# A change to a kernel

A Trainium2 kernel in raw Bass. Each change is traced through the code before it is run; then its result is given, and at the end why.

## The inputs

From the reference program:

~~~python
kernel_name = 'mk_decoder_postln_d2_seqx_r4_847a3f'
~~~

The reference program's inputs, by name, type and shape:

~~~text
x: float32 [16, 128, 512]
ctx_512: float32 [16, 128, 128]
L0_attn_wq: float32 [512, 512]
L0_attn_bq: float32 [512]
L0_attn_wk: float32 [128, 512]
L0_attn_bk: float32 [128]
L0_attn_wv: float32 [128, 512]
L0_attn_bv: float32 [128]
L0_attn_wo: float32 [512, 512]
L0_attn_bo: float32 [512]
L0_xattn_Wq: float32 [2048, 512]
L0_xattn_w_kc_q: float32 [16, 128, 384]
L0_xattn_w_kc_kv: float32 [16, 128, 128]
L0_xattn_W_qr: float32 [16, 384, 64]
L0_xattn_W_kr: float32 [16, 128, 64]
L0_xattn_Wo: float32 [512, 2048]
L0_ffn_w1: float32 [1408, 512]
L0_ffn_w2: float32 [1408, 512]
L0_ffn_w3: float32 [512, 1408]
L1_attn_Wqkv: float32 [512, 1536]
L1_attn_bqkv: float32 [1536]
L1_attn_Wout: float32 [512, 512]
L1_attn_bout: float32 [512]
L1_attn_slopes: float32 [16]
L1_xattn_Wq: float32 [512, 512]
L1_xattn_Wkv_expand: float32 [1024, 128]
L1_xattn_Wout: float32 [512, 512]
L1_ffn_gate_weight: float32 [8, 512]
L1_ffn_gate_up_weights: float32 [8, 704, 512]
L1_ffn_down_weights: float32 [8, 512, 352]
L1_ffn_shared_gate_up: float32 [1408, 512]
L1_ffn_shared_down: float32 [512, 704]
~~~

## The kernel

This version passes the check below. Parts that the changes do not touch are left out, as marked.

~~~python
import concourse.bass as bass
from concourse import mybir
from contextlib import ExitStack
F32 = mybir.dt.float32
F32R = mybir.dt.float32r
U32 = mybir.dt.uint32
ALU = mybir.AluOpType
ACT = mybir.ActivationFunctionType
AX = mybir.AxisListType.X
P = 128
B = 16
DM = 512
C = DM // P
GT = 4
G = B // GT
N = GT * P
H = 16
D = DM // H
KV = 4
XH = 16
XR = 64
XQ = 384
# ... lines 23 to 30 stand in the diff
NE = E + 2
FT = [128, 128, 96]
EPS = 1e-5
class Shared:
    pass
class Stats:
    def __init__(self, sb, i):
        self.six, self.mv = sb(f"six{i}", [P, 6]), sb(f"mv{i}", [P, 2])
        self.ve, self.rs, self.spare = sb(f"ve{i}", [P, 1]), sb(f"rs{i}", [P, 1]), sb(f"spare{i}", [P, 2])
class Transposer:
    def __init__(self, S, xth, xtl, sem):
        self.S, self.xth, self.xtl = S, xth, xtl
        self.full, self.hi, self.lo = sem("xt_full"), sem("xt_hi"), sem("xt_lo")
    def on_pe(self, pe):
        S = self.S
# ... lines 46 to 54 left out
    def on_dve(self, dve, t):
        dve.wait_ge(self.hi, t + 1)
        cols = slice(t * P, (t + 1) * P)
        dve.tensor_tensor(self.xtl[:, :, cols], four(self.S.bank[t % 2]), f32(self.xth[:, :, cols]),
                          ALU.subtract).then_inc(self.lo, 1)
class Chain:
    def __init__(self, eng, sem):
        self.eng, self.sem, self.base, self.k = eng, sem, 0, 0
# ... lines 63 to 66 left out
    def link(self, ins):
        self.eng.wait_ge(self.sem, self.mark(ins))
# ... lines 69 to 72 left out
def products(pe, out, wh, wl, xh, xl, first, last, **kw):
    pe.matmul(out, wh, xh, start=first, stop=False, **kw)
    pe.matmul(out, wh, xl, start=False, stop=False, **kw)
    return pe.matmul(out, wl, xh, start=False, stop=last, **kw)
class Phase:
    def __init__(self, nc, name):
        self.nc, self.name, self.ctx, self.sems = nc, name, ExitStack(), []
    def __enter__(self):
        return self
    def sb(self, name, shape, dt=F32):
        return self.ctx.enter_context(self.nc.sbuf_tensor(f"{self.name}_{name}", shape, dt))
    def sem(self, name):
        self.sems.append(self.ctx.enter_context(self.nc.semaphore(f"{self.name}_{name}")))
        return self.sems[-1]
# ... lines 87 to 94 left out
def four(bank):
    return bank[:, :].rearrange("p (c n) -> p c n", n=P)
def f32(ap):
    return ap.bitcast(F32)
def norm_stats(dve, ch, row, st, S):
    dve.tensor_copy(st.spare[:, 0:1], S.mhalf[:, :])
    ch.link(dve.bn_stats(out=st.six[:, :], in_=row))
    dve.tensor_copy(st.spare[:, 1:2], S.mhalf[:, :])
    ch.link(dve.bn_aggr(out=st.mv[:, :], in_=st.six[:, :]))
    return dve.tensor_scalar(st.ve[:, :], st.mv[:, 1:2], EPS, None, ALU.add)
def attention_phase(nc, S, kind, w):
# ... lines 106 to 112 left out
    with Phase(nc, kind) as phase:
        sb, sem = phase.sb, phase.sem
        xgh, xgl = sb("xgh", [P, C, N], F32R), sb("xgl", [P, C, N], F32R)
# ... lines 116 to 124 left out
        if soft:
            pr = sb("pr", [P, 2, 8, P])
            nb = sb("nb", [P, 2, 8])
            sums, rec = sb("sums", [P, 2, H]), sb("rec", [P, 2, H])
# ... lines 129 to 156 left out
        x_in = [sem(f"x_in{g}") for g in range(G)]
# ... lines 158 to 217 left out
        def tokens(b):
            return slice((b % GT) * P, (b % GT + 1) * P)
# ... lines 220 to 274 left out
            def split(p):
                src, hi, lo = pieces[p]
                n = src.shape[1] * src.shape[2]
                if kind == "gqa" and p < 2:
                    act.wait_ge(ws_rope, p + 1)
                else:
                    act.wait_ge(ws_in[p % 2], 16 * (p // 2 + 1))
                act.activation(flat(hi), ws[p % 2][:, 0:n], ACT.Copy).then_inc(ws_hi, 1)
# ... lines 283 to 367 left out
            def split(p):
                src, hi, lo = pieces[p]
                n = src.shape[1] * src.shape[2]
                if kind == "gqa" and p < 2:
                    rotate(p)
                dve.wait_ge(ws_hi, p + 1)
                dve.wait_ge(ws_in[p % 2], 16 * (p // 2 + 1))
                dve.tensor_tensor(flat(lo), ws[p % 2][:, 0:n], f32(flat(hi)), ALU.subtract).then_inc(ws_lo, 1)
# ... lines 376 to 559 left out
def latent_phase(nc, S, w):
    T = XH // 2
    GB = 2
    NG = B // GB
    NT = GB * P
    CB = DM + 3 * P + 3 * XR + P + DM
    with Phase(nc, "latent") as phase:
        sb, sem = phase.sb, phase.sem
# ... lines 568 to 574 left out
        xgh, xgl = sb("xgh", [P, C, NT], F32R), sb("xgl", [P, C, NT], F32R)
# ... lines 576 to 579 left out
        nb, sums, rec = sb("nb", [P, 8]), sb("sums", [P, 8]), sb("rec", [P, 8])
# ... lines 581 to 600 left out
        first = heads(0)[1:] + folds(0, 1) + heads(0)[:1] + folds(2) + ks(0, 0, 1, 2, 3) + folds(3) + qs(0, 0) + folds(4, 5, 6, 7) + qs(0, 1)
# ... lines 602 to 649 left out
        ys = {b: k + 1 for k, b in enumerate(e[1] for e in plan if e[0] == "y")}
# ... lines 651 to 799 left out
        def _(pe):
            for e in plan:
# ... lines 802 to 845 left out
                elif what == "S":
# ... lines 847 to 855 left out
                    for j in range(4):
                        for x in range(2):
                            rows = slice(XR * x, XR * (x + 1))
# ... lines 859 to 877 left out
                elif what in ("out0", "out1"):
# ... lines 879 to 884 left out
                    for j in range(4):
                        cols = slice(j * P, (j + 1) * P)
# ... lines 887 to 893 left out
def ternary_ffn_phase(nc, S, w):
    J = NF0
    with Phase(nc, "ternary") as phase:
        sb, sem = phase.sb, phase.sem
        xth, xtl = sb("xth", [P, C, B * P], F32R), sb("xtl", [P, C, B * P], F32R)
        RB = 3
        raw = sb("raw", [P, RB, 3, DM])
# ... lines 901 to 903 left out
        sg, hf = sb("sg", [P, 2, N]), sb("hf", [P, 2, N])
        hh, hl = sb("hh", [P, 2, N], F32R), sb("hl", [P, 2, N], F32R)
        st = [Stats(sb, i) for i in range(GT)]
        gate, up, yb = S.bank[0:2], S.bank[2:4], S.bank[4:8]
        raw_in = [sem(f"raw_in{b}") for b in range(RB)]
        summed, total, thr_done = sem("summed"), sem("total"), sem("thr_done")
        below_done, quant = sem("below_done"), sem("quant")
        gate_full, up_full, sig_done = sem("gate_full"), sem("up_full"), sem("sig_done")
        hf_done, hh_done, hl_done = sem("hf_done"), sem("hh_done"), sem("hl_done")
        down_done, y_free = sem("down_done"), sem("y_free")
# ... lines 914 to 943 left out
        def _(act):
            for t in range(B):
                xt.on_act(act, t)
            def body(g, first):
                for j in range(J + 1):
                    if j < J:
                        act.wait_ge(gate_full, g * J + (j + 1))
                        if j >= 2:
                            act.wait_ge(hf_done, g * J + (j - 1))
                        act.activation(sg[:, j % 2, :], gate[j % 2][:, :], ACT.Sigmoid).then_inc(sig_done, 1)
                    if j >= 1:
                        act.wait_ge(hf_done, g * J + j)
                        if j >= 3:
                            act.wait_ge(down_done, g * (J * GT) + (j - 2) * GT)
                        act.activation(hh[:, (j - 1) % 2, :], hf[:, (j - 1) % 2, :], ACT.Copy).then_inc(hh_done, 1)
            over_tokens(act, body)
        @block.vector
        def _(dve):
# ... lines 962 to 986 left out
            def body(g, first):
# ... lines 988 to 1018 left out
        def _(pe):
# ... lines 1020 to 1024 left out
            def body(g, first):
                toks = bass.ds(g * N, N)
                def ups(dst, m, j):
                    if first:
                        pe.wait_ge(quant, 3 * j + m + 1)
                    for c in range(C):
                        for n, x in enumerate((xth, xtl)):
                            a = pe.matmul(dst[:, :], wq[:, j, m, c * P:(c + 1) * P], x[:, c, toks],
                                          start=c == 0 and n == 0, stop=c == C - 1 and n == 1)
                    return a
                def down(j):
                    pe.wait_ge(hl_done, g * J + (j + 1))
                    if first:
                        pe.wait_ge(quant, 3 * j + 3)
                    for i in range(GT):
                        for n, h in enumerate((hh, hl)):
                            a = pe.matmul(yb[i][:, :], h[:, j % 2, i * P:(i + 1) * P], wq[:, j, 2, :],
                                          start=j == 0 and n == 0, stop=j == J - 1 and n == 1)
                        a.then_inc(down_done, 1)
                for j in range(J):
                    if j >= 2:
                        pe.wait_ge(sig_done, g * J + (j - 1))
                    ups(gate[j % 2], 0, j).then_inc(gate_full, 1)
                    if j >= 2:
                        pe.wait_ge(hf_done, g * J + (j - 1))
                    if j >= 2:
                        down(j - 2)
                    ups(up[j % 2], 1, j).then_inc(up_full, 1)
                down(J - 2)
                down(J - 1)
            over_tokens(pe, body)
        blocks.close()
def shared_ffn_phase(nc, S, w):
    WU, WD = 2 * F1 * C, len(FT) * DM
    WE = WU + WD
    J = len(FT)
# ... lines 1061 to 1067 stand in the diff
        gw = sb("gw", [P, C, E])
        gwh, gwl = (t[:, 0, 0:C * P].rearrange("p (c n) -> p c n", c=C) for t in (hh, hl))
# ... lines 1070 to 1084 stand in the diff
        diff_done, ex_done, router_chain = sem("diff_done"), sem("ex_done"), sem("router_chain")
        gate_full, up_full, sig_done = sem("gate_full"), sem("up_full"), sem("sig_done")
        hf_done, hh_done, hl_done = sem("hf_done"), sem("hh_done"), sem("hl_done")
        down_done, y_free = sem("down_done"), sem("y_free")
        blocks = ExitStack()
        block = blocks.enter_context(nc.Block())
        xt = Transposer(S, xth, xtl, sem)
# ... lines 1092 to 1095 left out
        def over_experts(eng, body):
            for s in range(2):
                body(s, s == 1)
        @block.sync
        def _(sp):
            sp.dma_start(gw[:, :, :], w["router"]).then_inc(gw_in, 16)
            sp.dma_start(route[:, :], w["route"]).then_inc(route_in, 16)
# ... lines 1103 to 1108 stand in the diff
            for t in range(B):
                for k in range(2):
                    at = bass.IndirectOffsetOnAxis(ap=S.pos[:, k * B + t:k * B + t + 1], axis=0)
# ... lines 1112 to 1123 stand in the diff
            act.wait_ge(gw_zero, 2)
            act.activation(gwh[:, :, 0:E], gw[:, :, :], ACT.Copy).then_inc(gw_hi, 1)
            for t in range(B):
                xt.on_act(act, t)
            act.wait_ge(raw_in, 16)
            act.activation(weh[:, 0, :], raw[:, :], ACT.Copy).then_inc(w_hi, 1)
# ... lines 1130 to 1139 stand in the diff
                    t = m * Q
                    for q in range(Q + 1):
                        if q >= 1:
                            act.wait_ge(hf_done, t + (2 * Q * s + q))
                            if q >= 3:
                                act.wait_ge(down_done, t * GT + GT * (2 * Q * s + q - 2))
                            b, r = (q - 1) % 2, FT[(q - 1) % J]
                            act.activation(hh[0:r, b, :], hf[0:r, b, :], ACT.Copy).then_inc(hh_done, 1)
                        if q < Q:
                            act.wait_ge(gate_full, t + (2 * Q * s + q + 1))
                            if q >= 2:
                                act.wait_ge(hf_done, t + (2 * Q * s + q - 1))
                            r = FT[q % J]
                            act.activation(sg[0:r, q % 2, :], gate[q % 2][0:r, :], ACT.Silu).then_inc(sig_done, 1)
            over_experts(act, body)
        @block.vector
        def _(dve):
            rc = Chain(dve, router_chain)
# ... lines 1158 to 1183 left out
            for dst, k in ((eq, 0), (lg, 1)):
                rc.link(dve.tensor_tensor(dst[:, :, :], io, b8(ixf[:, :, k]), ALU.is_equal))
            dve.tensor_scalar(before[:, :], S.dist[:, :], 0.0, None, ALU.is_gt)
            rc.link(dve.tensor_tensor(given[:, :, :], eq[:, :, :], lg[:, :, :], ALU.add))
            dve.tensor_copy(S.score[:, :], m8[:, :, 0:2])
            dve.tensor_reduce(count[:, :], given[:, :, :].rearrange("p t e -> p e t"), AX, ALU.add).then_inc(given_done, 1)
# ... lines 1190 to 1205 stand in the diff
            for k, own in ((0, eq), (1, lg)):
                a = dve.tensor_tensor(own[:, :, :], own[:, :, :], slot[:, :, :], ALU.mult)
            rc.link(a)
            for k, own in ((0, eq), (1, lg)):
                a = dve.tensor_reduce(posf[:, k, :], own[:, :, :], AX, ALU.add)
            rc.link(a)
            dve.tensor_copy(S.pos[:, :], posf[:, :, :].rearrange("p k t -> p (k t)")).then_inc(slots_done, 1)
            rc.link(dve.tensor_tensor(end[:, :], start[:, :], tiles[:, :], ALU.add))
# ... lines 1214 to 1222 stand in the diff
                with dve.Fori(0, G // 2) as m:
                    t = m * Q
                    def sums(gg):
                        if s == 0:
                            dve.wait_ge(scattered, m * (2 * 16 * 2 * GT) + (gg + 1) * 16 * 2 * GT)
                        for i in range(GT):
                            row = S.X[:, bass.ds(m * (2 * GT) + (gg * GT + i), 1), :].rearrange("p a n -> p (a n)")
                            dve.wait_ge(down_done, t * GT + GT * (2 * Q * s) + (gg * J * GT + (J - 1) * GT + i + 1))
                            dve.tensor_tensor(row, row, yb[i][:, :], ALU.add).then_inc(y_free, 1)
                    for q in range(Q + 1):
                        if q >= 1:
                            b, r = (q - 1) % 2, FT[(q - 1) % J]
                            dve.wait_ge(hh_done, t + (2 * Q * s + q))
                            dve.tensor_tensor(hl[0:r, b, :], hf[0:r, b, :], f32(hh[0:r, b, :]),
                                              ALU.subtract).then_inc(hl_done, 1)
# ... lines 1238 to 1251 left out
        def _(pe):
# ... lines 1253 to 1261 left out
            for g in range(G):
                if g >= 2:
                    pe.wait_ge(rt_copied, g - 1)
                cols = slice(g * N, (g + 1) * N)
# ... lines 1266 to 1279 left out
            def ups(dst, s, col, r, toks):
                for c in range(C):
                    m = products(pe, dst[0:r, :], up_w(weh, s, c, col, r), up_w(wel, s, c, col, r),
                                 xth[:, c, toks], xtl[:, c, toks], c == 0, c == C - 1)
                return m
            def body(s, last):
                with pe.Fori(0, G // 2) as m:
                    pe.wait_ge(w_lo, s + 1)
                    t = m * Q
                    def down(q):
                        j, r = q % J, FT[q % J]
                        pe.wait_ge(hl_done, t + (2 * Q * s + q + 1))
                        if j == 0 and q:
                            pe.wait_ge(y_free, m * (2 * GT) + (B * s + (q // J) * GT))
                        for i in range(GT):
                            cols = slice(i * P, (i + 1) * P)
                            ins = products(pe, yb[i][:, :], hh[0:r, q % 2, cols], hl[0:r, q % 2, cols],
                                           down_w(weh, s, j), down_w(wel, s, j), j == 0, j == J - 1)
                            ins.then_inc(down_done, 1)
                    for q in range(Q):
                        j = q % J
                        toks = bass.ds(m * (2 * N) + (q // J) * N, N)
                        if q >= 2:
                            pe.wait_ge(sig_done, t + (2 * Q * s + q - 1))
                        ups(gate[q % 2], s, j * P, FT[j], toks).then_inc(gate_full, 1)
                        if q >= 2:
                            pe.wait_ge(hf_done, t + (2 * Q * s + q - 1))
                        ups(up[q % 2], s, F1 + j * P, FT[j], toks).then_inc(up_full, 1)
                        if q >= 1:
                            down(q - 1)
                    down(Q - 1)
            over_experts(pe, body)
        blocks.close()
def expert_ffn_phase(nc, S, w):
# ... lines 1314 to 1384 stand in the diff
                pool.wait_ge(ve_done, t + 1)
                if t >= 2:
                    pool.wait_ge(x_done, t - 1)
                pool.tensor_tensor(out=st[t % 2].rs[:, :], in0=st[t % 2].ve[:, :], in1=S.mhalf[:, :],
# ... lines 1389 to 1450 stand in the diff
                               bias=shift[:, t % 2:t % 2 + 1]).then_inc(x_done, 1)
# ... lines 1452 to 1493 stand in the diff
                    dve.wait_ge(x_done, t - 1)
                dve.scalar_tensor_tensor(out=shift[:, t % 2:t % 2 + 1], in0=st[t % 2].mv[:, 0:1], scalar=-1.0,
                                         in1=st[t % 2].rs[:, :], op0=ALU.mult, op1=ALU.mult).then_inc(shift_done, 1)
# ... lines 1497 to 1506 stand in the diff
                dve.wait_ge(yg_used, 2 * t + 2)
                norm_stats(dve, ch, S.X[:, t, :], st[t % 2], S).then_inc(ve_done, 1)
# ... lines 1509 to 1563 stand in the diff
        S = Shared()
        def sb(n, shape, dt=F32):
            return ctx.enter_context(nc.sbuf_tensor(n, shape, dt))
        S.psum = ctx.enter_context(nc.psum_tensor("banks", [P, 8, N], F32))
        S.bank = [S.psum[:, i, :] for i in range(8)]
        S.X = sb("X", [P, B, DM])
# ... lines 1570 to 1585 stand in the diff
            @block.sync
            def _(sp):
                for dst, src in tables:
                    sp.dma_start(dst[:, :], src).then_inc(loaded, 16)
                sp.wait_ge(loaded, 16 * len(tables))
            @block.vector
# ... lines 1592 to 1597 left out
        if phases >= 2:
            latent_phase(nc, S, a["latent"])
        if phases >= 3:
            ternary_ffn_phase(nc, S, a["ternary"])
        if phases >= 4:
            attention_phase(nc, S, "decay", a["attn1"])
# ... lines 1604 to 1612 stand in the diff
            with nc.Block() as block:
                dbg = ctx.enter_context(nc.semaphore("dbg"))
                @block.sync
                def _(sp):
                    sp.dma_start(S.out_dram, S.X[:, :, :]).then_inc(dbg, 16)
                    sp.wait_ge(dbg, 16)
def layouts(i):
# ... lines 1620 to 1622 left out
    def rows(t):
        return np.ascontiguousarray(np.broadcast_to(t.reshape(1, -1), (P, t.size)))
    def cols(*ts):
# ... lines 1626 to 1649 left out
    up = [lay(i[f"L0_ffn_{k}"].T).reshape(P, C, NF0, P).transpose(0, 2, 1, 3).reshape(P, NF0, DM) for k in ("w1", "w2")]
    o["ternary.w"] = np.stack(up + [lay(i["L0_ffn_w3"].T)], 2)
    gu, dn = i["L1_ffn_gate_up_weights"], i["L1_ffn_down_weights"]
    sg, sd = i["L1_ffn_shared_gate_up"].reshape(2, 2, F1, DM), i["L1_ffn_shared_down"].reshape(DM, 2, F1)
# ... lines 1654 to 1662 left out
def tables():
# ... lines 1664 to 1667 left out
    def rope(pos, inv, repeat):
# ... lines 1669 to 1671 left out
        sn[:, :e.shape[1] // 2] *= -1
        return np.stack([np.cos(e), sn])
    r = rope(np.arange(H), inv, False)
    q = r.reshape(2, KV, H // KV, D).transpose(0, 2, 1, 3).reshape(2, DM)
    qk = np.concatenate([q, r[:, :KV].reshape(2, P)], 1)
    cols = np.concatenate([qk.reshape(2, 5, P), np.zeros((2, 3, P), f)], 1).transpose(2, 0, 1)
# ... lines 1678 to 1685 stand in the diff
         "kv_rope": rope(t, invk, True).transpose(1, 0, 2)}
    return {k: np.ascontiguousarray(v.astype(f)) for k, v in o.items()}
def kernel(**inputs):
    import concourse.bacc as bacc
    import numpy as np
    from concourse.bass_utils import run_bass_kernel_spmd
# ... lines 1692 to 1701 left out
~~~

## The check

Each version is built for the chip and then run in the instruction-level simulator with its race detector on. The run must end, and the outputs must be finite and agree with the reference within bounds. A version can fail by a data race, a semaphore race, a deadlock, NaN or inf, wrong values, a read of memory that it has not written, or a refusal by the build. The simulator fills memory that was never written with NaN and refuses most reads of bytes that still belong to an earlier tile.

## Change 1, to the kernel above

~~~diff
--- before.py
+++ after.py
@@ -23,8 +23,8 @@
 F0 = 1408
 NF0 = F0 // P
 E = 8
-ST = 2
-SN = ST * P
+SN = P
+MOST = B * P // SN
 TILES = (2 * B * P - E) // SN + E
 SLOTS = TILES * SN
 F1 = 352
@@ -1061,7 +1061,8 @@
     Q = 2 * J
     with Phase(nc, "shared") as phase:
         sb, sem = phase.sb, phase.sem
-        xth, xtl = sb("xth", [P, C, B * P], F32R), sb("xtl", [P, C, B * P], F32R)
+        xth = S.ring3[:, 0:C * B * P].rearrange("p (c n) -> p c n", c=C)
+        xtl = sb("xtl", [P, C, B * P], F32R)
         raw, weh, wel = S.raw, S.weh, S.wel
         sg, hf = sb("sg", [P, 2, N]), sb("hf", [P, 2, N])
         hh, hl = sb("hh", [P, 2, N], F32R), sb("hl", [P, 2, N], F32R)
@@ -1070,15 +1071,17 @@
         lg, ex, m8, eq = (sb(n, [P, B, E]) for n in ("lg", "ex", "m8", "eq"))
         ix, ixf = sb("ix", [P, B, E], U32), sb("ixf", [P, B, E])
         mx, rec = sb("mx", [P, B]), sb("rec", [P, B])
-        route = sb("route", [P, E + E * E + TILES + 1])
-        before, given = sb("before", [P, P]), sb("given", [P, B, E])
+        route = sb("route", [P, MOST + E * E + TILES])
+        scratch = sb("scratch", [P, 3, P])
+        before, past = scratch[:, 0, :], scratch[:, :, :].rearrange("p a n -> p (a n)")[:, 0:TILES * E].rearrange("p (i e) -> p i e", e=E)
+        given, slot = (scratch[:, k, :].rearrange("p (t e) -> p t e", e=E) for k in (1, 2))
         count, tiles, start, end = (sb(n, [P, E]) for n in ("count", "tiles", "start", "end"))
-        pairs, slot = sb("pairs", [P, E, E]), sb("slot", [P, B, E])
-        posf, past, owner = sb("posf", [P, 2, B]), sb("past", [P, TILES, E]), sb("owner", [P, TILES])
+        pairs = sb("pairs", [P, E, MOST])
+        posf, owner = sb("posf", [P, 2, B]), sb("owner", [P, TILES])
+        turns = sb("turns", [P, 2, TILES])
         gate, up, yb = S.bank[0:2], S.bank[2:4], S.bank[4:8]
         raw_in, w_hi, w_lo = sem("raw_in"), sem("w_hi"), sem("w_lo")
         route_in, given_done, ranked = sem("route_in"), sem("given_done"), sem("ranked")
-        tile_in = sem("tile_in")
         slots_done, rows_done, scattered = sem("slots_done"), sem("rows_done"), sem("scattered")
         gw_in, gw_zero, gw_hi, gw_lo = sem("gw_in"), sem("gw_zero"), sem("gw_hi"), sem("gw_lo")
         rt_full, rt_copied, lg_full = sem("rt_full"), sem("rt_copied"), sem("lg_full")
@@ -1103,6 +1106,8 @@
             sp.dma_start(raw[:, :], w["experts"][E * P:(E + 1) * P, :]).then_inc(raw_in, 16)
             sp.wait_ge(w_lo, 1)
             sp.dma_start(raw[:, :], w["experts"][(E + 1) * P:(E + 2) * P, :]).then_inc(raw_in, 16)
+            sp.wait_ge(w_lo, 2)
+            sp.dma_start(raw[:, :], w["experts"][0:P, :]).then_inc(raw_in, 16)
         @block.gpsimd
         def _(pool):
             pool.wait_ge(slots_done, 1)
@@ -1112,12 +1117,6 @@
                     pool.indirect_dma_start(S.x_slots, at, S.X[:, t, :], None).then_inc(scattered, 16)
                 if t % GT == GT - 1:
                     pool.wait_ge(scattered, 16 * 2 * (t + 1))
-            pool.wait_ge(rows_done, 1)
-            for i in range(2):
-                pool.wait_ge(w_lo, i + 2)
-                rows = bass.IndirectOffsetOnAxis(ap=S.weight_rows[:, i:i + 1], axis=0)
-                pool.indirect_dma_start(raw[:, :], None, w["experts"], rows).then_inc(tile_in, 16)
-                pool.wait_ge(tile_in, 16 * (i + 1))
         @block.scalar
         def _(act):
             act.wait_ge(gw_in, 16)
@@ -1130,10 +1129,7 @@
             act.wait_ge(diff_done, 1)
             act.activation(ex[:, :, :], lg[:, :, :], ACT.Exp).then_inc(ex_done, 1)
             def body(s, last):
-                if s == 0:
-                    act.wait_ge(raw_in, 32)
-                else:
-                    act.wait_ge(tile_in, 16)
+                act.wait_ge(raw_in, 32 + 16 * s)
                 act.wait_ge(gate_full, 2 * Q * s + 1)
                 act.activation(weh[:, 1 - s, :], raw[:, :], ACT.Copy).then_inc(w_hi, 1)
                 with act.Fori(0, G // 2) as m:
@@ -1190,16 +1186,15 @@
             dve.wait_ge(w_hi, 1)
             dve.tensor_tensor(wel[:, 0, :], raw[:, :], f32(weh[:, 0, :]), ALU.subtract).then_inc(w_lo, 1)
             dve.wait_ge(route_in, 16)
-            steps = route[:, 0:E].unsqueeze(1).broadcast_to((P, E, E))
-            earlier = route[:, E:E + E * E].rearrange("p (a b) -> p a b", b=E)
-            tile_ids = route[:, E + E * E:E + E * E + TILES]
-            e8 = lambda t: t[:, :].unsqueeze(2).broadcast_to((P, E, E))
+            steps = route[:, 0:MOST].unsqueeze(1).broadcast_to((P, E, MOST))
+            earlier = route[:, MOST:MOST + E * E].rearrange("p (a b) -> p a b", b=E)
+            tile_ids = route[:, MOST + E * E:MOST + E * E + TILES]
             dve.wait_ge(ranked, 1)
             rc.link(dve.tensor_copy(end[:, :], yb[1][:, 0:E]))
-            rc.link(dve.tensor_tensor(pairs[:, :, :], e8(end), steps, ALU.is_gt))
+            rc.link(dve.tensor_tensor(pairs[:, :, :], end[:, :].unsqueeze(2).broadcast_to((P, E, MOST)), steps, ALU.is_gt))
             rc.link(dve.tensor_reduce(tiles[:, :], pairs[:, :, :], AX, ALU.add))
-            rc.link(dve.tensor_tensor(pairs[:, :, :], earlier, tiles[:, :].unsqueeze(1).broadcast_to((P, E, E)), ALU.mult))
-            rc.link(dve.tensor_reduce(start[:, :], pairs[:, :, :], AX, ALU.add))
+            rc.link(dve.tensor_tensor(pairs[:, :, 0:E], earlier, tiles[:, :].unsqueeze(1).broadcast_to((P, E, E)), ALU.mult))
+            rc.link(dve.tensor_reduce(start[:, :], pairs[:, :, 0:E], AX, ALU.add))
             rc.link(dve.scalar_tensor_tensor(out=slot[:, :, :], in0=start[:, :].unsqueeze(1).broadcast_to((P, B, E)),
                                              scalar=float(SN), in1=yb[0][:, 0:B * E].rearrange("p (t e) -> p t e", e=E),
                                              op0=ALU.mult, op1=ALU.add))
@@ -1214,9 +1209,15 @@
             rc.link(dve.tensor_tensor(past[:, :, :], tile_ids.unsqueeze(2).broadcast_to((P, TILES, E)),
                                       end[:, :].unsqueeze(1).broadcast_to((P, TILES, E)), ALU.is_ge))
             rc.link(dve.tensor_reduce(owner[:, :], past[:, :, :], AX, ALU.add))
-            rc.link(dve.tensor_scalar(owner[:, :], owner[:, :], E - 1.0, float(P), ALU.min, ALU.mult))
-            p_id = route[:, E + E * E + TILES:E + E * E + TILES + 1]
-            dve.tensor_scalar(S.weight_rows[:, :], owner[:, :], p_id, None, ALU.add).then_inc(rows_done, 1)
+            rc.link(dve.tensor_scalar(owner[:, :], owner[:, :], E - 1.0, None, ALU.min))
+            for k in range(2):
+                a = dve.tensor_scalar(turns[:, k, :], owner[:, :], 3.0 * k + 3.0, -3.0, ALU.is_ge, ALU.mult)
+            rc.link(a)
+            rc.link(dve.tensor_tensor(turns[:, 0, :], turns[:, 0, :], turns[:, 1, :], ALU.add))
+            dve.tensor_tensor(S.ring[:, :], owner[:, :], turns[:, 0, :], ALU.add).then_inc(rows_done, 1)
+            dve.tensor_scalar(S.owner1[:, :], owner[:, :], 1.0, None, ALU.add).then_inc(rows_done, 1)
+            dve.tensor_scalar(S.free_at[:, :], end[:, :], 1.0, None, ALU.add).then_inc(rows_done, 1)
+            dve.wait_ge(rows_done, 3)
             def body(s, last):
                 dve.wait_ge(w_hi, s + 2)
                 dve.tensor_tensor(wel[:, 1 - s, :], raw[:, :], f32(weh[:, 1 - s, :]), ALU.subtract).then_inc(w_lo, 1)
@@ -1314,71 +1315,81 @@
     WU, WD = 2 * F1 * C, len(FT) * DM
     WE = WU + WD
     J = len(FT)
-    PIECES = [slice(0, WU // 2), slice(WU // 2, WU), slice(WU, WE)]
-    NP = len(PIECES)
-    GB = 4
+    HW = J * P
+    PIECES = [slice(i * WE // 3, (i + 1) * WE // 3) for i in range(3)]
+    NX = 4
     with Phase(nc, "expert") as phase:
         sb, sem = phase.sb, phase.sem
-        raw = [sb("raw", [P, WE]), S.raw]
+        raw = [S.raw, sb("raw", [P, WE])]
         weh, wel = S.weh, S.wel
-        xin = sb("xin", [P, 2, ST * DM])
-        xgh, xgl = sb("xgh", [P, 2, C, SN], F32R), sb("xgl", [P, 2, C, SN], F32R)
-        sg, hf = sb("sg", [P, 2, SN]), sb("hf", [P, 2, SN])
-        hh, hl = sb("hh", [P, 2, SN], F32R), sb("hl", [P, 2, SN], F32R)
-        ys = sb("ys", [P, 2, ST, DM])
-        yg = sb("yg", [P, GB, DM])
+        xin = sb("xin", [P, NX, DM])
+        yg = xin
+        xgh, xgl = sb("xgh", [P, 2, C, P], F32R), sb("xgl", [P, 2, C, P], F32R)
+        sg, hf = sb("sg", [P, 2, F1]), sb("hf", [P, 2, F1])
+        hth, htl = sb("hth", [P, 2, HW], F32R), sb("htl", [P, 2, HW], F32R)
+        ys = sb("ys", [P, 2, DM])
         st = [Stats(sb, i) for i in range(2)]
-        shift = sb("shift", [P, 2])
-        gate, up, yb, tr = S.bank[0:2], S.bank[2:4], S.bank[4:6], S.bank[6:8]
+        shift, spare = sb("shift", [P, 2]), sb("spare", [P, 2])
+        gate, up, yb, tr, ht = S.bank[0:2], S.bank[2:4], S.bank[4:6], S.bank[6], S.bank[7]
+        first_in = [sem(f"first_in{b}") for b in range(2)]
         raw_in = [sem(f"raw_in{b}") for b in range(2)]
-        x_in = [sem(f"x_in{b}") for b in range(2)]
+        x_in = [sem(f"x_in{b}") for b in range(NX)]
         y_out = [sem(f"y_out{b}") for b in range(2)]
-        yg_in = [sem(f"yg_in{b}") for b in range(GB)]
-        w_hi, w_lo = sem("w_hi"), sem("w_lo")
+        yg_in = [sem(f"yg_in{b}") for b in range(NX)]
+        w_hi, w_ready, tile_done = sem("w_hi"), sem("w_ready"), sem("tile_done")
         tr_full, tr_hi, tr_lo = sem("tr_full"), sem("tr_hi"), sem("tr_lo")
-        gate_full, up_full, sig_done = sem("gate_full"), sem("up_full"), sem("sig_done")
-        hf_done, hh_done, hl_done = sem("hf_done"), sem("hh_done"), sem("hl_done")
-        down_done, y_copied, yg_used = sem("down_done"), sem("y_copied"), sem("yg_used")
+        gate_full, up_full, sig_done, hf_done = sem("gate_full"), sem("up_full"), sem("sig_done"), sem("hf_done")
+        ht_full, ht_hi, ht_lo = sem("ht_full"), sem("ht_hi"), sem("ht_lo")
+        y_copied, yg_used = sem("y_copied"), sem("yg_used")
         ve_done, rs_done, dve_chain = sem("ve_done"), sem("rs_done"), sem("dve_chain")
         shift_done, x_done, stored = sem("shift_done"), sem("x_done"), sem("stored")
-        def over_tiles(eng, body):
-            assert TILES % 2 == 1
-            for i in range(3):
-                body(i, i % 2, i == 0, False)
-            with eng.Fori(0, (TILES - 5) // 2) as n:
-                for s in range(2):
-                    body(n * 2 + (s + 3), (s + 3) % 2, False, False)
-            body(TILES - 2, 1, False, False)
-            body(TILES - 1, 0, False, True)
-        def at_rows(t, i):
-            v = t.rearrange("(i a p) n -> i p a n", a=ST, p=P)
-            return v[i] if isinstance(i, int) else v[bass.ds(i, 1)].rearrange("o p a n -> (o p) a n")
+        def rows(t, i):
+            return t[i * P:(i + 1) * P, :]
         blocks = ExitStack()
         block = blocks.enter_context(nc.Block())
         @block.sync
         def _(sp):
-            def load(i, b):
-                sp.dma_start(xin[:, b, :].rearrange("p (a n) -> p a n", a=ST), at_rows(S.x_slots, i)).then_inc(x_in[b], 16)
-            load(0, 0)
-            load(1, 1)
-            def body(i, b, first, last):
-                if not last and not (isinstance(i, int) and i == TILES - 2):
-                    sp.wait_ge(tr_full, i * ST + ST)
-                    load(i + 2, b)
-                sp.wait_ge(y_copied, i * ST + ST)
-                sp.dma_start(at_rows(S.y_slots, i), ys[:, b, :, :]).then_inc(y_out[b], 16)
-            over_tiles(sp, body)
-            with sp.Fori(0, G) as g:
+            def load(i):
+                sp.dma_start(xin[:, i % NX, :], rows(S.x_slots, i)).then_inc(x_in[i % NX], 16)
+            for i in range(NX):
+                load(i)
+            for e in (1, 2):
+                sp.dma_start(raw[e % 2][:, :], w["experts"][e * P:(e + 1) * P, :]).then_inc(first_in[e % 2], 16)
+            for i in range(TILES):
+                if i + NX < TILES:
+                    sp.wait_ge(tr_full, i + 1)
+                    load(i + NX)
+                sp.wait_ge(y_copied, i + 1)
+                sp.dma_start(rows(S.y_slots, i), ys[:, i % 2, :]).then_inc(y_out[i % 2], 16)
+            for g in range(G):
                 sp.wait_ge(x_done, g * GT + GT)
-                sp.dma_start(S.out_dram[:, bass.ds(g * GT, GT), :], S.X[:, bass.ds(g * GT, GT), :]).then_inc(stored, 16)
+                sp.dma_start(S.out_dram[:, g * GT:(g + 1) * GT, :], S.X[:, g * GT:(g + 1) * GT, :]).then_inc(stored, 16)
             sp.wait_ge(stored, 16 * G)
         @block.gpsimd
         def _(pool):
-            for i in range(2, TILES):
-                if i >= 3:
-                    pool.wait_ge(w_lo, (i - 2) * NP)
-                rows = bass.IndirectOffsetOnAxis(ap=S.weight_rows[:, i:i + 1], axis=0)
-                pool.indirect_dma_start(raw[i % 2][:, :], None, w["experts"], rows).then_inc(raw_in[i % 2], 16)
+            pool.memset(spare[:, 1:2], 0.0).then_inc(w_ready, 1)
+            pool.memset(spare[:, 0:1], 0.0).then_inc(tile_done, 1)
+            pool.wait_ge(tile_done, 1)
+            for e in range(1, E):
+                b = e % 2
+                if e >= 3:
+                    free = pool.value_load(S.free_at[0:1, e - 3:e - 2], min_val=1, max_val=TILES + 1)
+                    pool.wait_ge(tile_done, free)
+                    pool.tensor_tensor(out=spare[:, 1:2], in0=spare[:, 0:1], in1=spare[:, 0:1], op=ALU.add)
+                if e < 3:
+                    pool.wait_ge(first_in[b], 16)
+                else:
+                    pool.wait_ge(raw_in[b], 16 * ((e - 1) // 2))
+                for p in range(3):
+                    pool.tensor_copy(weh[:, e % 3, PIECES[p]], raw[b][:, PIECES[p]]).then_inc(w_hi, 1)
+                for p in range(3):
+                    pool.wait_ge(w_hi, 3 * (e - 1) + p + 1)
+                    a = pool.tensor_tensor(out=wel[:, e % 3, PIECES[p]], in0=raw[b][:, PIECES[p]],
+                                           in1=f32(weh[:, e % 3, PIECES[p]]), op=ALU.subtract)
+                a.then_inc(w_ready, 1)
+                if e + 2 < E:
+                    pool.wait_ge(w_ready, e + 1)
+                    pool.dma_start(raw[b][:, :], w["experts"][(e + 2) * P:(e + 3) * P, :]).then_inc(raw_in[b], 16)
             for b in range(2):
                 pool.wait_ge(y_out[b], 16 * ((TILES + 1 - b) // 2))
             def norm(t):
@@ -1389,62 +1400,41 @@
                                    op=ALU.pow).then_inc(rs_done, 1)
             for n in range(2 * B):
                 t, k = n // 2, n % 2
-                if n >= GB:
-                    pool.wait_ge(yg_used, n - GB + 1)
+                if n >= NX:
+                    pool.wait_ge(yg_used, n - NX + 1)
                 at = bass.IndirectOffsetOnAxis(ap=S.pos[:, k * B + t:k * B + t + 1], axis=0)
-                pool.indirect_dma_start(yg[:, n % GB, :], None, S.y_slots, at).then_inc(yg_in[n % GB], 16)
-                if k == 1 and n >= GB:
+                pool.indirect_dma_start(yg[:, n % NX, :], None, S.y_slots, at).then_inc(yg_in[n % NX], 16)
+                if k == 1 and n >= NX:
                     norm(t - 2)
             norm(B - 2)
             norm(B - 1)
         @block.scalar
         def _(act):
-            def split(i, b, p):
-                if p == 0 and not (isinstance(i, int) and i == 1):
-                    act.wait_ge(raw_in[b], i * 8 + (-8 if b else 0))
-                act.activation(weh[:, b, PIECES[p]], raw[b][:, PIECES[p]], ACT.Copy).then_inc(w_hi, 1)
-            def tokens(i, b):
-                for a in range(ST):
-                    act.wait_ge(tr_full, i * ST + (a + 1))
-                    act.activation(xgh[:, b, :, a * P:(a + 1) * P], four(tr[a]), ACT.Copy).then_inc(tr_hi, 1)
-            def sums(i, b, fills):
-                for a in range(ST):
-                    act.wait_ge(down_done, i * (J * ST) + ((J - 1) * ST + a + 1))
-                    if a == 0 and fills is not None:
-                        act.wait_ge(y_out[b], fills)
-                    act.activation(ys[:, b, a, :], yb[a][:, :], ACT.Copy).then_inc(y_copied, 1)
-            tokens(0, 0)
-            def body(i, b, first, last):
-                for j in range(J):
-                    q = (b + j) % 2
-                    if not first or j >= 1:
-                        hidden(i, j - 1, 1 - q, first)
-                    if not first and j == 1:
-                        early = isinstance(i, int) and i < 3
-                        sums(i + -1, 1 - b, None if early else i * 8 + (-8 if b else -16))
-                    act.wait_ge(gate_full, i * J + (j + 1))
-                    if not first or j >= 2:
-                        act.wait_ge(hf_done, i * J + (j - 1))
-                    r = FT[j]
-                    act.activation(sg[0:r, q, :], gate[q][0:r, 0:SN], ACT.Silu).then_inc(sig_done, 1)
-                    if not last and j == 0:
-                        tokens(i + 1, 1 - b)
-                    if not last and j == 1:
-                        if not first:
-                            act.wait_ge(down_done, i * (J * ST))
-                        split(i + 1, 1 - b, 0)
-                        split(i + 1, 1 - b, 1)
-                    if not last and j == 2:
-                        split(i + 1, 1 - b, 2)
-            def hidden(i, j, q, first):
-                act.wait_ge(hf_done, i * J + (j + 1))
-                if not first or j >= 2:
-                    act.wait_ge(down_done, i * (J * ST) + (j - 1) * ST)
-                r = FT[j % J]
-                act.activation(hh[0:r, q, :], hf[0:r, q, :], ACT.Copy).then_inc(hh_done, 1)
-            over_tiles(act, body)
-            hidden(TILES - 1, J - 1, (J - 1) % 2, False)
-            sums(TILES - 1, 0, 16 * (TILES // 2))
+            def tokens(i):
+                act.wait_ge(tr_full, i + 1)
+                if i >= 2:
+                    act.wait_ge(up_full, i - 1)
+                act.activation(xgh[:, i % 2, :, :], four(tr), ACT.Copy).then_inc(tr_hi, 1)
+            def store(i):
+                act.wait_ge(tile_done, i + 2)
+                if i >= 2:
+                    act.wait_ge(y_out[i % 2], 16 * (i // 2))
+                act.activation(ys[:, i % 2, :], yb[i % 2], ACT.Copy).then_inc(y_copied, 1)
+            tokens(0)
+            for i in range(TILES):
+                act.wait_ge(gate_full, i + 1)
+                if i >= 2:
+                    act.wait_ge(hf_done, i - 1)
+                act.activation(sg[:, i % 2, :], gate[i % 2][:, 0:F1], ACT.Silu).then_inc(sig_done, 1)
+                if i + 1 < TILES:
+                    tokens(i + 1)
+                if i >= 1:
+                    store(i - 1)
+                act.wait_ge(ht_full, i + 1)
+                if i >= 2:
+                    act.wait_ge(tile_done, i)
+                act.activation(hth[:, i % 2, :], ht[:, 0:HW], ACT.Copy).then_inc(ht_hi, 1)
+            store(TILES - 1)
             for t in range(B):
                 act.wait_ge(shift_done, t + 1)
                 act.activation(S.X[:, t, :], S.X[:, t, :], ACT.Identity, scale=st[t % 2].rs[:, :],
@@ -1452,42 +1442,24 @@
         @block.vector
         def _(dve):
             ch = Chain(dve, dve_chain)
-            def split(i, b, p):
-                dve.wait_ge(w_hi, i * NP + (p + 1 - NP))
-                dve.tensor_tensor(wel[:, b, PIECES[p]], raw[b][:, PIECES[p]], f32(weh[:, b, PIECES[p]]),
-                                  ALU.subtract).then_inc(w_lo, 1)
-            def tokens(i, b):
-                for a in range(ST):
-                    dve.wait_ge(tr_hi, i * ST + (a + 1))
-                    cols = slice(a * P, (a + 1) * P)
-                    dve.tensor_tensor(xgl[:, b, :, cols], four(tr[a]), f32(xgh[:, b, :, cols]),
-                                      ALU.subtract).then_inc(tr_lo, 1)
-            def hidden(i, j, q):
-                r = FT[j % J]
-                dve.wait_ge(hh_done, i * J + (j + 1))
-                dve.tensor_tensor(hl[0:r, q, :], hf[0:r, q, :], f32(hh[0:r, q, :]), ALU.subtract).then_inc(hl_done, 1)
-            tokens(0, 0)
-            def body(i, b, first, last):
-                for j in range(J):
-                    q = (b + j) % 2
-                    r = FT[j]
-                    if not first or j >= 1:
-                        hidden(i, j - 1, 1 - q)
-                    dve.wait_ge(sig_done, i * J + (j + 1))
-                    dve.wait_ge(up_full, i * J + (j + 1))
-                    if not first or j >= 2:
-                        dve.wait_ge(hh_done, i * J + (j - 1))
-                    dve.tensor_tensor(hf[0:r, q, :], sg[0:r, q, :], up[q][0:r, 0:SN], ALU.mult).then_inc(hf_done, 1)
-                    if not last:
-                        if j == 0:
-                            tokens(i + 1, 1 - b)
-                        if j == 1:
-                            split(i + 1, 1 - b, 0)
-                            split(i + 1, 1 - b, 1)
-                        if j == 2:
-                            split(i + 1, 1 - b, 2)
-            over_tiles(dve, body)
-            hidden(TILES - 1, J - 1, (J - 1) % 2)
+            def tokens(i):
+                dve.wait_ge(tr_hi, i + 1)
+                if i >= 2:
+                    dve.wait_ge(up_full, i - 1)
+                dve.tensor_tensor(xgl[:, i % 2, :, :], four(tr), f32(xgh[:, i % 2, :, :]), ALU.subtract).then_inc(tr_lo, 1)
+            tokens(0)
+            for i in range(TILES):
+                dve.wait_ge(sig_done, i + 1)
+                dve.wait_ge(up_full, i + 1)
+                if i >= 2:
+                    dve.wait_ge(ht_full, i - 1)
+                dve.tensor_tensor(hf[:, i % 2, :], sg[:, i % 2, :], up[i % 2][:, 0:F1], ALU.mult).then_inc(hf_done, 1)
+                if i + 1 < TILES:
+                    tokens(i + 1)
+                dve.wait_ge(ht_hi, i + 1)
+                if i >= 2:
+                    dve.wait_ge(tile_done, i)
+                dve.tensor_tensor(htl[:, i % 2, :], ht[:, 0:HW], f32(hth[:, i % 2, :]), ALU.subtract).then_inc(ht_lo, 1)
             def shifts(t):
                 dve.wait_ge(rs_done, t + 1)
                 if t >= 2:
@@ -1497,10 +1469,10 @@
             for t in range(B):
                 for k in range(2):
                     n = 2 * t + k
-                    dve.wait_ge(yg_in[n % GB], 16 * (n // GB + 1))
+                    dve.wait_ge(yg_in[n % NX], 16 * (n // NX + 1))
                     if k:
                         dve.wait_ge(yg_used, n)
-                    dve.scalar_tensor_tensor(out=S.X[:, t, :], in0=yg[:, n % GB, :], scalar=S.score[:, 2 * t + k:2 * t + k + 1],
+                    dve.scalar_tensor_tensor(out=S.X[:, t, :], in0=yg[:, n % NX, :], scalar=S.score[:, 2 * t + k:2 * t + k + 1],
                                              in1=S.X[:, t, :], op0=ALU.mult, op1=ALU.add).then_inc(yg_used, 1)
                 if t >= 1:
                     shifts(t - 1)
@@ -1509,55 +1481,59 @@
             shifts(B - 1)
         @block.tensor
         def _(pe):
-            def transposes(i, b, first):
-                pe.wait_ge(x_in[b], i * 8 + (8 if b else 16))
-                for a in range(ST):
-                    if not first:
-                        pe.wait_ge(tr_lo, i * ST + (a - ST + 1))
-                    for c in range(C):
-                        m = pe.transpose(tr[a][:, c * P:(c + 1) * P], xin[:, b, a * DM + c * P:a * DM + (c + 1) * P],
-                                         S.ident[:, :])
-                    m.then_inc(tr_full, 1)
-            def ups(dst, b, col, r):
+            def owner(i):
+                ring = pe.value_load(S.ring[0:1, i:i + 1], min_val=0, max_val=2)
+                order = pe.value_load(S.owner1[0:1, i:i + 1], min_val=1, max_val=E)
+                return ring, order
+            def transposes(i):
+                pe.wait_ge(x_in[i % NX], 16 * (i // NX + 1))
+                if i:
+                    pe.wait_ge(tr_lo, i)
                 for c in range(C):
-                    at = slice(c * 2 * F1 + col, c * 2 * F1 + col + r)
-                    m = products(pe, dst[0:r, 0:SN], weh[:, b, at], wel[:, b, at], xgh[:, b, c, :], xgl[:, b, c, :],
-                                 c == 0, c == C - 1)
+                    m = pe.transpose(tr[:, c * P:(c + 1) * P], xin[:, i % NX, c * P:(c + 1) * P], S.ident[:, :])
+                m.then_inc(tr_full, 1)
+            def moving(t, ring, lo, n, r=P):
+                return t[0:r, bass.ds(ring, 1), lo:lo + n].rearrange("p a n -> p (a n)")
+            def ups(dst, i, ring, col):
+                for c in range(C):
+                    at = c * 2 * F1 + col
+                    m = products(pe, dst[:, 0:F1], xgh[:, i % 2, c, :], xgl[:, i % 2, c, :],
+                                 moving(weh, ring, at, F1), moving(wel, ring, at, F1), c == 0, c == C - 1)
                 return m
-            def down(i, j, q, b, first):
-                pe.wait_ge(hl_done, i * J + (j + 1))
-                if j == 0 and not first:
-                    pe.wait_ge(y_copied, i * ST)
-                r = FT[j]
-                for a in range(ST):
-                    cols = slice(a * P, (a + 1) * P)
-                    at = slice(WU + j * DM, WU + (j + 1) * DM)
-                    products(pe, yb[a][:, :], hh[0:r, q, cols], hl[0:r, q, cols], weh[0:r, b, at], wel[0:r, b, at],
-                             j == 0, j == J - 1).then_inc(down_done, 1)
-            transposes(0, 0, True)
-            def body(i, b, first, last):
+            def down(i, ring):
+                pe.wait_ge(ht_lo, i + 1)
+                if i >= 2:
+                    pe.wait_ge(y_copied, i - 1)
                 for j in range(J):
-                    q = (b + j) % 2
-                    if j == 0:
-                        pe.wait_ge(tr_lo, i * ST + ST)
-                        if not first:
-                            pe.wait_ge(w_lo, i * NP + (2 - NP))
-                    if not first or j >= 2:
-                        pe.wait_ge(sig_done, i * J + (j - 1))
-                    ups(gate[q], b, j * P, FT[j]).then_inc(gate_full, 1)
-                    if not first or j >= 2:
-                        pe.wait_ge(hf_done, i * J + (j - 1))
-                    ups(up[q], b, F1 + j * P, FT[j]).then_inc(up_full, 1)
-                    if j == 0 and not first:
-                        down(i + -1, J - 1, 1 - q, 1 - b, False)
-                    if j == 1 and not first:
-                        pe.wait_ge(w_lo, i * NP)
-                    if j >= 1:
-                        down(i, j - 1, 1 - q, b, first)
-                    if j == 0 and not last:
-                        transposes(i + 1, 1 - b, False)
-            over_tiles(pe, body)
-            down(TILES - 1, J - 1, (J - 1) % 2, 0, False)
+                    r, cols = FT[j], slice(j * P, (j + 1) * P)
+                    m = products(pe, yb[i % 2], hth[0:r, i % 2, cols], htl[0:r, i % 2, cols],
+                                 moving(weh, ring, WU + j * DM, DM, r), moving(wel, ring, WU + j * DM, DM, r),
+                                 j == 0, j == J - 1)
+                m.then_inc(tile_done, 1)
+            transposes(0)
+            rings = [owner(0)]
+            for i in range(TILES):
+                ring, order = rings[i]
+                pe.wait_ge(w_ready, order)
+                pe.wait_ge(tr_lo, i + 1)
+                if i >= 2:
+                    pe.wait_ge(sig_done, i - 1)
+                ups(gate[i % 2], i, ring, 0).then_inc(gate_full, 1)
+                if i >= 2:
+                    pe.wait_ge(hf_done, i - 1)
+                ups(up[i % 2], i, ring, F1).then_inc(up_full, 1)
+                if i + 1 < TILES:
+                    rings.append(owner(i + 1))
+                    transposes(i + 1)
+                if i >= 1:
+                    down(i - 1, rings[i - 1][0])
+                pe.wait_ge(hf_done, i + 1)
+                if i >= 1:
+                    pe.wait_ge(ht_lo, i)
+                for j in range(J):
+                    m = pe.transpose(ht[0:FT[j], j * P:(j + 1) * P], hf[:, i % 2, j * P:j * P + FT[j]], S.ident[:, :])
+                m.then_inc(ht_full, 1)
+            down(TILES - 1, rings[TILES - 1][0])
         blocks.close()
 def build(nc, a, out, phases=6):
     with ExitStack() as ctx:
@@ -1570,16 +1546,18 @@
         S.ident, S.ones_f = sb("ident", [P, P]), sb("ones_f", [P, P])
         S.mhalf, S.iota = sb("mhalf", [P, 1]), sb("iota", [P, E])
         S.tern_part = sb("tern_part", [P, 3 * G])
-        S.tril, S.upper, S.causal = sb("tril", [P, P]), sb("upper", [P, P]), sb("causal", [P, P])
         S.dist = sb("dist", [P, P])
         S.x_dram = a[""]["x"].rearrange("b p n -> p b n")
         S.ctx_dram = a[""]["ctx"].rearrange("b p n -> p b n")
         S.out_dram = out.rearrange("b p n -> p b n")
         S.x_slots, S.y_slots = (nc.dram_tensor(n, (SLOTS, DM), F32).ap() for n in ("x_slots", "y_slots"))
-        S.pos, S.weight_rows = sb("pos", [P, 2 * B], U32), sb("weight_rows", [P, TILES], U32)
+        S.pos, S.free_at = sb("pos", [P, 2 * B], U32), sb("free_at", [P, E], U32)
+        S.ring, S.owner1 = sb("ring", [P, TILES], U32), sb("owner1", [P, TILES], U32)
         S.score = sb("score", [P, 2 * B])
         S.ternary = a["ternary"]["w"]
         S.rope_rows, S.rope_cols, S.kv_rope = a[""]["rope_rows"], a[""]["rope_cols"], a[""]["kv_rope"]
+        masks = ctx.enter_context(ExitStack())
+        S.tril, S.upper, S.causal = (masks.enter_context(nc.sbuf_tensor(n, [P, P], F32)) for n in ("tril", "upper", "causal"))
         loaded, S.ones_set = ctx.enter_context(nc.semaphore("tables_in")), ctx.enter_context(nc.semaphore("ones_set"))
         tables = [(S.ident, a[""]["ident"]), (S.tril, a[""]["tril"]), (S.upper, a[""]["upper"]), (S.causal, a[""]["causal"]), (S.dist, a[""]["dist"]), (S.iota, a[""]["iota"])]
         with nc.Block() as block:
@@ -1604,9 +1582,12 @@
         if phases >= 5:
             attention_phase(nc, S, "causal", a["cross1"])
         if phases >= 6:
+            masks.close()
             WE = 2 * F1 * C + len(FT) * DM
             S.raw = sb("weights_raw", [P, WE])
-            S.weh, S.wel = sb("weh", [P, 2, WE], F32R), sb("wel", [P, 2, WE], F32R)
+            weights = sb("weights", [P, 3, 2, WE], F32R)
+            S.weh, S.wel = weights[:, :, 0, :], weights[:, :, 1, :]
+            S.ring3 = weights[:, 2, :, :].rearrange("p h n -> p (h n)")
             shared_ffn_phase(nc, S, a["expert"])
             expert_ffn_phase(nc, S, a["expert"])
         else:
@@ -1678,8 +1659,7 @@
     invk = (1.0 / f(10000.0) ** (np.arange(0, P, 2, dtype=f) / f(P))).astype(f)
     d = t[:, None] - t[None, :]
     earlier = np.arange(E)[:, None] > np.arange(E)[None, :]
-    route = np.concatenate([np.arange(E) * SN, earlier.reshape(-1), np.arange(TILES)])
-    route = np.concatenate([np.tile(route, (P, 1)), t[:, None]], 1)
+    route = np.tile(np.concatenate([np.arange(MOST) * SN, earlier.reshape(-1), np.arange(TILES)]), (P, 1))
     o = {"expert.route": route, "ident": np.eye(P), "tril": np.where(d >= 0, 1.0, 0.0), "upper": np.where(d <= 0, 1.0, 0.0),
          "causal": np.where(d >= 0, 0.0, -1e38), "dist": np.maximum(-d, 0), "iota": np.tile(np.arange(E), (P, 1)),
          "rope_rows": np.broadcast_to(qk, (P, 2, DM + P)), "rope_cols": cols,
~~~

### Trace

1. The diff in order.
 - Constants: `SN = P`, `MOST = 16`, `TILES = (4096-8)//128+8 = 39`, `SLOTS = 4992`.
 - Shared buffers: `xth` becomes a view of `S.ring3`. `before`, `given`, `slot` and `past` share `scratch`; `turns` is new and `pairs` is `[P,8,16]`.
 - Shared queues: SP loads expert 0 into `raw`, and the pool gathers and `tile_in` go.
 - Shared DVE: routing now yields `S.ring`, `S.owner1` and `S.free_at`.
 - Expert phase: rewritten for 128-token tiles, with a three-deep weight ring split on GpSimd, tokens stationary, `hf` transposed through bank 7, and the semaphores `first_in`, `w_ready`, `tile_done`, `ht_*`.
 - Build: masks closed early, `weights [P,3,2,WE]`. Tables: `route` is 16+64+39 wide.

2. Space in the shared phase. WE = 2816+1536 = 4352, so 17408 B.
 - `weights` 104448, `S.raw` 17408, X 32768: 154624.
 - Globals (`ident`, `ones_f`, `dist` 1536; the small ones 684) 2220: 156844.
 - `xtl` 32768: 189612. `sg,hf,hh,hl` 16384: 205996. `gw` 128: 206124.
 - `lg,ex,m8,eq` 2048, `ix,ixf` 1024, `mx,rec` 128: 209324.
 - `route` 476, `scratch` 1536, four `[P,E]` 128, `pairs` 512, `posf` 128, `owner` 156, `turns` 312: 212572.
 The Trainium skill's SBUF page gives 224-16 = 208 KiB, or 212992 B. That leaves 420 B; rounding each size to 32 B costs about 70. It fits narrowly, unless the builder keeps several hundred bytes of its own.

3. Space in the expert phase: 154624 + 2220 + second `raw` 17408 + `xin` 8192 + `xgh,xgl` 8192 + `sg,hf` 5632 + `hth,htl` 6144 + `ys` 4096 + about 112 = 206620. It fits.

4. Does the `xth` view fit, and who overwrites it? `ring3` has 8704 columns and 8192 are used. The shared phase splits only into `weh[:, 0]` and `weh[:, 1]`. Ring slot 2 is first written at e=2 in the expert phase, after `blocks.close()`. The masks are the last global tensors allocated, and `before` comes from `S.dist`.

5. Expert 0 load. SP waits `w_lo` 2, which body(0)'s subtract reaches, so `raw` is free. ACT at s=1 waits `raw_in` 48. It also waits `gate_full` 2Q+1 = 13, one more than the 12 gates of s=0, so PE has passed every read of `weh[:,0]`. Expert 0 ends in slot 0, as the ring needs.

6. Scratch aliasing. `past` takes columns 0..311 over `before`, `given` and the head of `slot`. The last reader of `slot` is the multiply closed by `rc.link(a)`. `given` and `before` feed the ranking, awaited by `dve.wait_ge(ranked, 1)`; its matmuls are left out. `past` follows both.

7. Routing arithmetic. A count of 2048 gives 16 tiles, equal to MOST. `turns` subtracts 3 from owner 3 up and 3 more from 6 up, so 7 gives 1 and 5 gives 2: owner mod 3. Trailing tiles clamp to 7. `free_at` = end+1, at most 40 = `TILES + 1`. All three tables are written before `rows_done` 3.

8. Weight ring on GpSimd. Odd e: e=1 `first_in[1]`; 3, 5, 7 wait `raw_in[1]` 16, 32, 48. Even: e=2 `first_in[0]`; 4, 6 wait 16, 32. Each reload follows `wait_ge(w_ready, e + 1)`, one in flight per buffer. `w_hi` at e=1 goes to 3 and at e=7 to 21, matching `3 * (e - 1) + p + 1`. Operands are SBUF only, legal for GpSimd. At e=3 slot 0 is rewritten after `tile_done >= end[0]+1`, so expert 0's last `down` is finished.

9. Can that wait cycle? `down(i-1)` is issued after `ups` of tile i, which waits `w_ready >= owner+1`. If tile i-1 belongs to expert e-3 and tile i to e, Pool waits for a `down` that PE has not reached. This needs two consecutive experts with no tokens. With 4096 assignments over 8 experts the next tile is normally of e-2, already prepared. Nothing printed forces empty experts, so this is only a data-dependent risk.

10. PE, ACT and DVE at i=0, 1, 2, 38.
 - i=0: gate, up, `transposes(1)` with `tr_lo` 1, hidden transposes, `ht_full` 1.
 - i=1: `down(0)` waits `ht_lo` 1 and makes `tile_done` 2; `store(0)` waits 2.
 - i=2: `gate[0]` waits `sig_done` 1, `up[0]` waits `hf_done` 1, `hf[0]` waits `ht_full` 1, `hth[0]` and `htl[0]` wait `tile_done` 2, `xgh[0]` was filled after `up_full` 1, and `down(2)` later waits `y_copied` 1.
 - i=38: `down(38)` brings `tile_done` to 40, and `store(38)` waits 40.
 Each wait listed for i=2 names tile i-2 of the same slot, and no cycle appears.

11. Bank sharing. `tr` (6) and `ht` (7) are single. PE rewrites them after `tr_lo` and `ht_lo`, and DVE reads after ACT through `tr_hi` and `ht_hi`. That meets the Trainium skill's PSUM rule of guarding by bank.

12. Is `ht[:, 0:HW]` partly unwritten? Transpose j=2 writes rows 0..95 only, but ACT reads 128 rows. Rows 96..127 of columns 256..383 hold the shared phase's `yb[3]`, the same tensor and bank, written across 128 partitions by `down`. They are finite, and `down` here takes `0:r` with r=96.

13. Dynamic operand. `moving` merges a size-one `a` (stride 8704) with n=352. The removed `at_rows` merged a size-one `o` of stride 256 rows with `p` of stride one row, so such a merge is accepted. Bounds: WU+2*512+512 = 4352 = WE. The output of 352 or 512 columns fits one bank.

14. Tail. `y_out` waits (40-b)//2 = 20 and 19, against 20 even and 19 odd tiles. `yg = xin` is written after those waits, so every transpose of `xin` is complete. `x_in`: load(i+4) follows `tr_full` i+1.

15. Mixed increments on `tile_done`. Pool's second memset and PE's `down` both increment it, and `pool.wait_ge(tile_done, 1)` could on paper be met by PE's first, since PE is released by the first memset's `w_ready`. In practice PE must finish two tiles of gate and up and a hidden round trip first, while the memset is the next Pool instruction. Other waits: ≥2 in `store(0)` needs both, because `down(1)` needs `hth(1)`, which follows `store(0)`. So only this one wait is ambiguous, and a strict detector could report it. The data under it (`spare`) feeds no output.

16. Forecast. Slot reuse, bank guards, counts and space close. The riskiest new access is Pool's overwrite of a ring slot that PE reads through a register, closed by `pool.wait_ge(tile_done, free)` with free = end+1. Remaining risks, in order, are the ambiguous `tile_done` wait, the thin space margin and the empty-expert cycle. A pass is the likelier outcome.

Verdict before the run: it passes the check (chance of passing: 66 in 100).

### Result

The version failed with a semaphore race.

~~~text
SemaphoreRace: PE (I-18408) increments semaphore 154:expert_tile_done from 1 to 2 and is not ordered after Pool (I-16601)'s wait for it >= 1, which can be met by Pool (I-16599) (incremented it to 1) and also by this update: on hardware the wait may pass after either.
~~~

## Trying a fix

Step 15 found it: I-16599 is the memset of `spare[:, 0:1]`, I-16601 `pool.wait_ge(tile_done, 1)`, and I-18408, taking semaphore 154 from 1 to 2, PE's first `down`. The repair must release PE through `w_ready` only after Pool's wait; swapping the memsets does that.

~~~diff
--- before.py
+++ after.py
@@ -1368,7 +1368,7 @@
         @block.gpsimd
         def _(pool):
-            pool.memset(spare[:, 1:2], 0.0).then_inc(w_ready, 1)
             pool.memset(spare[:, 0:1], 0.0).then_inc(tile_done, 1)
             pool.wait_ge(tile_done, 1)
+            pool.memset(spare[:, 1:2], 0.0).then_inc(w_ready, 1)
             for e in range(1, E):
                 b = e % 2
~~~

PE's first `pe.wait_ge(w_ready, order)` now needs an increment issued after Pool's wait, so every PE increment of `tile_done` follows that wait. Counts and space are unchanged. The memset of `spare[:, 1:2]` is covered by `pool.wait_ge(w_ready, 2)` at e=1, before the sum at e=3 writes there. What remains is a fault later in the expert phase that this stop hid, such as a ring slot read through a register or the empty-expert cycle. Chance of passing: 82 in 100.

The patched version passed the check.

The run confirms that the reported race is gone and that no other fault shows on these inputs; the patched version was not run on a chip. The patch cures the fault: the memset that raises `w_ready` now follows Pool's set-up wait. It gives up only PE's chance to start expert 0's products before that wait. The patch does more than swap the memsets: it also puts the one that raises `w_ready` below the wait. Nor is that release the only repair: with a `pe.wait_ge(tile_done, 1)` before the first `down`, PE's increment would be ordered after the increment that Pool's wait counts.

## Why change 1 failed

For a wait for at least a count, another increment is safe when it is ordered after the wait, or after the increments that the wait counted. PE's was ordered after neither. This is the semaphore rule of the check. The removed lines kept one producer to a semaphore here: DVE raised `w_lo` and PE raised `down_done`. The change gave `tile_done` two.

On a chip the printed code shows no harm to an output. An early pass would leave only `spare[:, 0:1]` unguarded. It is first read at e=3, after further `w_ready` waits on later Pool work, and its sum feeds nothing. This is not run on a chip.

The trace in hindsight. Step 15 found the exact pair, then dismissed it with "In practice PE must finish two tiles of gate and up and a hidden round trip first". That is a timing estimate, not an order. The stated check counts a semaphore race as a failure. With tiles 0 and 1 both owned by expert 0, no wait of PE, ACT or DVE before `down(0)` depends on Pool passing its set-up wait. Only a tile 1 of a later expert would add one, through `pe.wait_ge(w_ready, order)`. Step 15 should have ended as a certain finding for such inputs, and step 16 should not have ranked it as a mere remaining risk under a pass.

The harm argument in step 15, that `spare` feeds no output, does not answer the check. The space sums of steps 2 and 3 recount correctly. The empty-expert cycle of step 9 is also in the patched version, whose `free_at` wait and `down` order are unchanged; it depends on the data, and no run shows it.

To carry over. When a semaphore is raised by two engines, check for each wait whether an increment that it does not count could meet it, and require that increment to be ordered after the wait or after the increments that the wait counts. Being much slower is not an order.
